# Ordering of the row-form second layer's PSUM writes against the first layer's ReLU reads in the DLRM tower kernel

A Trainium2 kernel in raw Bass, reviewed for correctness before it was run.

## The reference

~~~python
import numpy as np
import jax
import jax.numpy as jnp
def _softmax(x, axis=-1):
    return jax.nn.softmax(x, axis=axis)
def _gelu(x):
    return jax.nn.gelu(x, approximate=True)
def _silu(x):
    return jax.nn.silu(x)
def _sigmoid(x):
    return jax.nn.sigmoid(x)
def _layernorm(x, axis=-1, eps=1e-05):
    m = jnp.mean(x, axis=axis, keepdims=True)
    v = jnp.var(x, axis=axis, keepdims=True)
    return (x - m) / jnp.sqrt(v + eps)
def _scatter_add(tgt, idx, src, axis=0):
    return tgt.at[idx].add(src)
def _segment_sum(src, seg, n):
    return jax.ops.segment_sum(src, seg, n)
kernel_name = 'mk_dlrm_tower_d1_rec_r8_4334e6'
def setup_inputs(seed: int=0):
    np.random.seed(seed)
    _w = jnp.asarray
    def _rec_inputs():
        import jax
        import jax.numpy as jnp
        _tk = jax.random.key(seed)
        dense_ctx = jax.random.normal(jax.random.fold_in(_tk, 190), (512, 16), jnp.float32)
        ids = jnp.stack([jax.random.randint(jax.random.fold_in(_tk, 200 + f), (512,), 0, v, jnp.int32) for f, v in enumerate([125000, 12500, 12500, 1250, 12500, 1000, 12500, 1250, 1250, 12500, 1000, 12500, 1000, 1250, 12500, 1250, 1250, 1250, 1250, 12500, 1250, 1250, 1250, 1000, 1000, 1000, 1250])], axis=1)
        tbl_0 = 0.05 * jax.random.normal(jax.random.fold_in(_tk, 500 + 0), (125000, 128), jnp.float32)
        tbl_1 = 0.05 * jax.random.normal(jax.random.fold_in(_tk, 500 + 1), (12500, 128), jnp.float32)
        tbl_2 = 0.05 * jax.random.normal(jax.random.fold_in(_tk, 500 + 2), (12500, 128), jnp.float32)
        tbl_3 = 0.05 * jax.random.normal(jax.random.fold_in(_tk, 500 + 3), (1250, 128), jnp.float32)
        tbl_4 = 0.05 * jax.random.normal(jax.random.fold_in(_tk, 500 + 4), (12500, 128), jnp.float32)
        tbl_5 = 0.05 * jax.random.normal(jax.random.fold_in(_tk, 500 + 5), (1000, 128), jnp.float32)
        tbl_6 = 0.05 * jax.random.normal(jax.random.fold_in(_tk, 500 + 6), (12500, 128), jnp.float32)
        tbl_7 = 0.05 * jax.random.normal(jax.random.fold_in(_tk, 500 + 7), (1250, 128), jnp.float32)
        tbl_8 = 0.05 * jax.random.normal(jax.random.fold_in(_tk, 500 + 8), (1250, 128), jnp.float32)
        tbl_9 = 0.05 * jax.random.normal(jax.random.fold_in(_tk, 500 + 9), (12500, 128), jnp.float32)
        tbl_10 = 0.05 * jax.random.normal(jax.random.fold_in(_tk, 500 + 10), (1000, 128), jnp.float32)
        tbl_11 = 0.05 * jax.random.normal(jax.random.fold_in(_tk, 500 + 11), (12500, 128), jnp.float32)
        tbl_12 = 0.05 * jax.random.normal(jax.random.fold_in(_tk, 500 + 12), (1000, 128), jnp.float32)
        tbl_13 = 0.05 * jax.random.normal(jax.random.fold_in(_tk, 500 + 13), (1250, 128), jnp.float32)
        tbl_14 = 0.05 * jax.random.normal(jax.random.fold_in(_tk, 500 + 14), (12500, 128), jnp.float32)
        tbl_15 = 0.05 * jax.random.normal(jax.random.fold_in(_tk, 500 + 15), (1250, 128), jnp.float32)
        tbl_16 = 0.05 * jax.random.normal(jax.random.fold_in(_tk, 500 + 16), (1250, 128), jnp.float32)
        tbl_17 = 0.05 * jax.random.normal(jax.random.fold_in(_tk, 500 + 17), (1250, 128), jnp.float32)
        tbl_18 = 0.05 * jax.random.normal(jax.random.fold_in(_tk, 500 + 18), (1250, 128), jnp.float32)
        tbl_19 = 0.05 * jax.random.normal(jax.random.fold_in(_tk, 500 + 19), (12500, 128), jnp.float32)
        tbl_20 = 0.05 * jax.random.normal(jax.random.fold_in(_tk, 500 + 20), (1250, 128), jnp.float32)
        tbl_21 = 0.05 * jax.random.normal(jax.random.fold_in(_tk, 500 + 21), (1250, 128), jnp.float32)
        tbl_22 = 0.05 * jax.random.normal(jax.random.fold_in(_tk, 500 + 22), (1250, 128), jnp.float32)
        tbl_23 = 0.05 * jax.random.normal(jax.random.fold_in(_tk, 500 + 23), (1000, 128), jnp.float32)
        tbl_24 = 0.05 * jax.random.normal(jax.random.fold_in(_tk, 500 + 24), (1000, 128), jnp.float32)
        tbl_25 = 0.05 * jax.random.normal(jax.random.fold_in(_tk, 500 + 25), (1000, 128), jnp.float32)
        tbl_26 = 0.05 * jax.random.normal(jax.random.fold_in(_tk, 500 + 26), (1250, 128), jnp.float32)
        _rk = jax.random.fold_in(_tk, 7)
        W_top1 = 0.0521996 * jax.random.normal(jax.random.fold_in(_tk, 801), (367, 512), jnp.float32)
        W_top2 = 0.0441942 * jax.random.normal(jax.random.fold_in(_tk, 802), (512, 256), jnp.float32)
        W_top3 = 0.0625 * jax.random.normal(jax.random.fold_in(_tk, 803), (256, 1), jnp.float32)
        b_top1 = jnp.zeros((512,), jnp.float32)
        b_top2 = jnp.zeros((256,), jnp.float32)
        return (dense_ctx, ids, tbl_0, tbl_1, tbl_2, tbl_3, tbl_4, tbl_5, tbl_6, tbl_7, tbl_8, tbl_9, tbl_10, tbl_11, tbl_12, tbl_13, tbl_14, tbl_15, tbl_16, tbl_17, tbl_18, tbl_19, tbl_20, tbl_21, tbl_22, tbl_23, tbl_24, tbl_25, tbl_26, W_top1, b_top1, W_top2, b_top2, W_top3)
    dense_ctx, ids, tbl_0, tbl_1, tbl_2, tbl_3, tbl_4, tbl_5, tbl_6, tbl_7, tbl_8, tbl_9, tbl_10, tbl_11, tbl_12, tbl_13, tbl_14, tbl_15, tbl_16, tbl_17, tbl_18, tbl_19, tbl_20, tbl_21, tbl_22, tbl_23, tbl_24, tbl_25, tbl_26, W_top1, b_top1, W_top2, b_top2, W_top3 = _rec_inputs()
    def _L0_rec_setup():
        import jax, jax.numpy as jnp
        import numpy as np
        NUM_FEATURES = 27
        EMBED_DIM = 128
        BATCH = 4096
        key = jax.random.key(seed)
        inputs = jax.random.normal(key, (BATCH, NUM_FEATURES, EMBED_DIM), dtype=jnp.float32)
        return {'inputs': inputs}
    _L0_rec_all = _L0_rec_setup()
    _L0_rec_in = {k: v for k, v in _L0_rec_all.items() if k in ()}
    del _L0_rec_all
    return {'dense_ctx': dense_ctx, 'ids': ids, 'tbl_0': tbl_0, 'tbl_1': tbl_1, 'tbl_2': tbl_2, 'tbl_3': tbl_3, 'tbl_4': tbl_4, 'tbl_5': tbl_5, 'tbl_6': tbl_6, 'tbl_7': tbl_7, 'tbl_8': tbl_8, 'tbl_9': tbl_9, 'tbl_10': tbl_10, 'tbl_11': tbl_11, 'tbl_12': tbl_12, 'tbl_13': tbl_13, 'tbl_14': tbl_14, 'tbl_15': tbl_15, 'tbl_16': tbl_16, 'tbl_17': tbl_17, 'tbl_18': tbl_18, 'tbl_19': tbl_19, 'tbl_20': tbl_20, 'tbl_21': tbl_21, 'tbl_22': tbl_22, 'tbl_23': tbl_23, 'tbl_24': tbl_24, 'tbl_25': tbl_25, 'tbl_26': tbl_26, 'W_top1': W_top1, 'b_top1': b_top1, 'W_top2': W_top2, 'b_top2': b_top2, 'W_top3': W_top3}
def reference(dense_ctx, ids, tbl_0, tbl_1, tbl_2, tbl_3, tbl_4, tbl_5, tbl_6, tbl_7, tbl_8, tbl_9, tbl_10, tbl_11, tbl_12, tbl_13, tbl_14, tbl_15, tbl_16, tbl_17, tbl_18, tbl_19, tbl_20, tbl_21, tbl_22, tbl_23, tbl_24, tbl_25, tbl_26, W_top1, b_top1, W_top2, b_top2, W_top3):
    import jax
    import jax.numpy as jnp
    def _L0_rec_ref(inputs):
        import jax, jax.numpy as jnp
        import numpy as np
        NUM_FEATURES = 27
        EMBED_DIM = 128
        BATCH = 4096
        interactions = jnp.einsum('bnd,bmd->bnm', inputs, inputs)
        n = inputs.shape[1]
        i, j = jnp.triu_indices(n, k=1)
        return interactions[:, i, j]
    e = jnp.stack([tbl_0[ids[:, 0]], tbl_1[ids[:, 1]], tbl_2[ids[:, 2]], tbl_3[ids[:, 3]], tbl_4[ids[:, 4]], tbl_5[ids[:, 5]], tbl_6[ids[:, 6]], tbl_7[ids[:, 7]], tbl_8[ids[:, 8]], tbl_9[ids[:, 9]], tbl_10[ids[:, 10]], tbl_11[ids[:, 11]], tbl_12[ids[:, 12]], tbl_13[ids[:, 13]], tbl_14[ids[:, 14]], tbl_15[ids[:, 15]], tbl_16[ids[:, 16]], tbl_17[ids[:, 17]], tbl_18[ids[:, 18]], tbl_19[ids[:, 19]], tbl_20[ids[:, 20]], tbl_21[ids[:, 21]], tbl_22[ids[:, 22]], tbl_23[ids[:, 23]], tbl_24[ids[:, 24]], tbl_25[ids[:, 25]], tbl_26[ids[:, 26]]], axis=1)
    z = _L0_rec_ref(e)
    z = z.reshape(z.shape[0], -1)
    h = jnp.concatenate([z, dense_ctx], axis=1)
    h = jnp.maximum(h @ W_top1 + b_top1, 0.0)
    h = jnp.maximum(h @ W_top2 + b_top2, 0.0)
    y = h @ W_top3
    return y
_drawn_inputs = setup_inputs
def setup_inputs(seed=0):
    import zlib
    import numpy as np
    out = dict(_drawn_inputs(seed))
    spreads = {'b_top1': (0.0, 0.1), 'b_top2': (0.0, 0.1)}
    factors = {}
    for name, (base, spread) in spreads.items():
        noise = np.random.default_rng([zlib.crc32(name.encode()), seed]).standard_normal(out[name].shape)
        drawn = base * np.exp(spread * noise) if base else spread * noise
        out[name] = jnp.asarray(drawn.astype(out[name].dtype))
    for name, factor in factors.items():
        out[name] = (out[name] * factor).astype(out[name].dtype)
    return out
~~~

## The kernel before

This version failed with a data race:

~~~text
PsumBankConflict: PSUM bank conflict (core 0): PE WRITE(psH) and the earlier DVE READ(psH) both use PSUM bank 6, partitions 0-31, and nothing orders them: the earlier instruction is DVE instruction #63 and engine PE is only synchronized with DVE instructions through #62. Two engines may not access one 2048-byte PSUM bank within the same 32-partition quadrant at the same time, reads included and whether or not their bytes overlap (here partitions 0-127 on DVE and 0-127 on PE): the bank is one single-ported RAM per partition and the hardware does not arbitrate. On trn2 the NEFF runs to completion and NRT reports TRAINIUM_NC_ERROR_TYPE_PSUM_COLLISION (NRT_EXEC_COMPLETED_WITH_ERR, code 1004), a colliding read can return corrupted data and a colliding Activation or DVE write is mostly dropped; measured for every pairing of a PE write, an Activation read or write and a DVE read or write in one block, clean across quadrants and across banks. Order the two with a semaphore wait, or put them on different banks. (neuron-cc's scheduler fences such pairs, in a pass concourse does not run; Tile serializes the accesses to each PSUM bank.)
[cut]
~~~

~~~python
import concourse.bass as bass
from concourse import mybir
from contextlib import ExitStack
def dlrm_tower(nc, dense_rows, ids, picked_ids, gathered_tables, picked_tables,
               w1_chunks, b1_cols, w2, b2_cols, b2_row, w3_cols, w3_row, out):
    fp32 = mybir.dt.float32
    fp32r = mybir.dt.float32r
    i32 = mybir.dt.int32
    ALU = mybir.AluOpType
    ACT = mybir.ActivationFunctionType
    P = 128
    FG = len(gathered_tables) - LATE
    FP, B = picked_ids.shape
    F = FG + FP
    D = gathered_tables[0].shape[1]
    T = B // P
    S = 2
    G = P // S
    H = 4 // S
    R = P // H
    Q = S * H
    GH = G // H
    QUADS = []
    TILE_QUADS = []
    for t in range(T):
        features = FG + (LATE if t == 0 else 0)
        QUADS += [(t, list(range(f, min(f + 4, features)))) for f in range(0, features, 4)]
        TILE_QUADS.append(len(QUADS))
    NQ = len(QUADS)
    def looked_up(k):
        return slice(P if k >= FP - LATE else 0, B)
    def how_many(k):
        return B - looked_up(k).start
    GB = 16 // S
    GU = 2 * GB
    U = GH // GU
    DN = dense_rows.shape[0]
    NC = len(CHUNKS)
    PAIR_ROWS = [sum(end - first for step, offset, first, end in chunk) for chunk in CHUNKS]
    DENSE_IN = 2
    DH = DN // DENSE_IN
    ROWS = [n + (DH if c < DENSE_IN else 0) for c, n in enumerate(PAIR_ROWS)]
    N1 = w2.shape[0] // P
    N2 = w2.shape[1] // P
    ORDER = [0, 2, 1, 3]
    V = P
    CH = [t.shape[0] // V for t in picked_tables]
    CM = max(CH)
    WARM_UP = 14
    BY_ACT = [2 if chunks == min(CH) and k > 0 else 3 for k, chunks in enumerate(CH)]
    HOT_SPLIT = 3
    TABLES = 3
    RING = 10
    DUE = [1, 2, 3, 4, 5, 6, 7, 8, 9]
    PROGRESS_AT = [0, 0, 0, 0, 1, 2, 3, 4, 5, 7, 8, 9, 10, 12, 13, 14, 15, 16, 17, 18, 20,
                   21, 22, 23, 24, 25, 26, 27, 28, 29, 30, 31, 32, 33, 34, 35, 36, 37, 38, 39, 40,
                   42, 43, 44, 45, 47, 48, 49, 51, 52, 53, 54, 56, 56, 58, 58, 60, 61, 62, 63, 64, 66]
    DURING_PICKS = len(DUE)
    BY_CHUNK = (0, T - 1)
    L1_SIGNALS = [0, N1, N1 + 2, N1 + 4]
    SP_READS = [(0, 1), (0, 1, 2), (0, 1, 2), (0,)]
    ACT_READS = [(2,), (), (), (1,)]
    POOL_READS = (2,)
    ctx = ExitStack()
    with ctx:
        def sb(name, shape, dt=fp32):
            return ctx.enter_context(nc.sbuf_tensor(name, shape, dt))
        def pb(name, shape, dt=fp32):
            return ctx.enter_context(nc.psum_tensor(name, shape, dt))
        def sem(name):
            return ctx.enter_context(nc.semaphore(name))
        ids_sb = sb("ids_sb", [P, T * FG + LATE], i32)
        pick_ids = sb("pick_ids", [V, TABLES, B], i32)
        row_int = sb("row_int", [V, 2, CM], i32)
        row_no = sb("row_no", [V, 2, CM])
        table = sb("table", [V, TABLES, CM, D])
        parts = sb("parts", [V, 2, 2, CM, D], fp32r)
        hot = sb("hot", [V, 2, CM, B], fp32r)
        ident = sb("ident", [P, P])
        rows = sb("rows", [P, RING, 4, D])
        ET = sb("ET", [P, T, G, F, S])
        gram = sb("gram", [P, 2, S, F, GH])
        zT = sb("zT", [P, T, NC, P])
        w1_sb = sb("w1_sb", [P, NC, N1 * P])
        w2_sb = sb("w2_sb", [P, N1, N2 * P])
        w3_sb = sb("w3_sb", [P, N2])
        b1_sb = sb("b1_sb", [P, N1])
        b2_sb = sb("b2_sb", [P, N2])
        h1 = sb("h1", [P, 2, N1, P])
        h2 = sb("h2", [P, N2, P])
        b2_rows = sb("b2_rows", [P, N2 * P])
        w3_rows = sb("w3_rows", [P, N2 * P])
        h2_rows = sb("h2_rows", [P, N2 * P])
        y_cols = sb("y_cols", [P, T - 1])
        y_rows = sb("y_rows", [T - 1, P])
        y_sb = table[0:1, 0, 0, 0:P]
        psT = pb("psT", [P, 2, 4, P])
        psG = pb("psG", [P, 2, 2, 512])
        psH = pb("psH", [P, 2, 4, P])
        def h1_psum(t, n):
            return psG[:, n // 2, n % 2, 0:P] if t in BY_CHUNK else psH[:, n // 2, n % 2, :]
        def h2_rows_psum(t):
            return (psT[:, 0, 0:2, :] if t == 2 else psH[:, 0, 2:4, :]).rearrange("p n s -> p (n s)")
        def last_h2_psum(n):
            return psH[:, n, 2, :]
        y_psum = psH[0:1, 0, 3, :]
        y_rows_psum = psT[0:T - 1, 1, 0, :]
        def picked_psum(k):
            if k == FP - 2:
                return psH[:, 0, 0:T - 1, :].rearrange("p t s -> p (t s)")
            return psG[:, 0, 0, 0:B - P] if k == FP - 1 else psG[:, k % 2, 0, :]
        psN = psH[:, 1, 0, 0:2 * CM].rearrange("p (x c) -> p x c", x=2)
        grams = nc.dram_tensor("pair_grams", (T, S, G, F * GH), fp32, kind="Internal").ap()
        ids_in = sem("ids_in")
        banks_zero = sem("banks_zero")
        ident_zero = sem("ident_zero")
        ident_ready = sem("ident_ready")
        w1_in = sem("w1_in")
        w2_in = sem("w2_in")
        small_in = sem("small_in")
        dense_in = sem("dense_in")
        gathered = [sem(f"gathered_{n}") for n in range(NQ)]
        pick_ids_in = [sem(f"pick_ids_in_{k}") for k in range(FP)]
        row_int_ready = sem("row_int_ready")
        row_no_ready = sem("row_no_ready")
        table_in = [sem(f"table_in_{k}") for k in range(FP)]
        distance_ready = sem("distance_ready")
        last_hot_ready = sem("last_hot_ready")
        hot_ready = sem("hot_ready")
        high_ready = sem("high_ready")
        first_half_ready = sem("first_half_ready")
        low_ready = sem("low_ready")
        filled = sem("filled")
        picked = sem("picked")
        progress = sem("progress")
        picked_out = sem("picked_out")
        et_dve = sem("et_dve")
        et_act = sem("et_act")
        multiplied = [sem(f"multiplied_{h}") for h in range(H)]
        gram_dve = sem("gram_dve")
        gram_act = sem("gram_act")
        gram_out = [sem(f"gram_out_{t}") for t in range(T)]
        chunk_in = [[sem(f"chunk_in_{t}_{c}") for c in range(NC)] for t in range(T)]
        l1_done = sem("l1_done")
        l2_done = sem("l2_done")
        l3_done = sem("l3_done")
        h1_dve = sem("h1_dve")
        h1_act = sem("h1_act")
        rows_added = sem("rows_added")
        y_cols_ready = sem("y_cols_ready")
        y_turned = sem("y_turned")
        y_rows_ready = sem("y_rows_ready")
        h2_dve = sem("h2_dve")
        h2_act = sem("h2_act")
        y_ready = sem("y_ready")
        out_done = sem("out_done")
        def write_gram(eng, t, s):
            eng.dma_start(grams[t, s, :, :], gram[s:P:S, t % 2, s, :, :].rearrange("q j g -> q (j g)")
                          ).then_inc(gram_out[t], 16)
        def wait_written(eng, t):
            eng.wait_ge(gram_out[t], 16 * S)
        def read_pairs(eng, t, c):
            r = 0
            for step, offset, first, end in CHUNKS[c]:
                n = end - first
                src = grams[t, :, :, :].rearrange("s (h i) x -> (s h) (i x)", h=H)
                src = src[:, 0:step * GH * end].rearrange("q (m k g) -> k m q g", k=step, g=GH)
                eng.dma_start(zT[r:r + n, t, c, :].rearrange("r (q g) -> r q g", q=Q),
                              src[offset, first:end, :, :]).then_inc(chunk_in[t][c], 16)
                r += n
        def row_number(k, c):
            return row_no[:, int(CH[k] != min(CH)), c:c + 1]
        BY_DVE = [n >= DURING_PICKS and n % 2 == 0 for n in range(NQ)]
        def wait_copied(eng, n):
            if sum(BY_DVE[:n]):
                eng.wait_ge(et_dve, sum(BY_DVE[:n]))
            if n - sum(BY_DVE[:n]):
                eng.wait_ge(et_act, n - sum(BY_DVE[:n]))
        def quad_views(n):
            t, fs = QUADS[n]
            return (ET[:, t, :, fs[0]:fs[-1] + 1, :],
                    psT[:, n % 2, 0:len(fs), :].rearrange("d f (s g) -> d g f s", s=S))
        def copied_by_dve(t):
            return U * (t + 1) + (1 if t == T - 1 else 0)
        def unit_pieces(m):
            if m < U * T - 1:
                return [(0, GB, psG[:, m % 2, 0, :]), (GB, GU, psG[:, m % 2, 1, :])]
            return [(0, GB, psG[:, 1, 0, :]), (GB, GB + GB // 2, psG[:, 1, 1, :]),
                    (GB + GB // 2, GU, psT[:, 1, :, :].rearrange("p f s -> p (f s)"))]
        def unit_views(m, piece):
            t, u = divmod(m, U)
            first, end, bank = unit_pieces(m)[piece]
            return (gram[:, t % 2, :, :, GU * u + first:GU * u + end].rearrange("p s j g -> p g j s"),
                    bank[:, 0:S * F * (end - first)].rearrange("p (g j s) -> p g j s", j=F, s=S))
        def units(t):
            return [("unit", U * t + u) for u in range(U)]
        def quads(a, b):
            return [("quad", n) for n in range(a, b)]
        steps = units(0) + [("write", 0), ("prepare", FP - 1), ("pick", FP - 2)] + quads(9, 10) + [("pick", FP - 1)]
        steps += quads(10, 12) + [("read", 0)] + units(1) + [("write", 1), ("layer1", 0)] + quads(12, 13)
        steps += [("layer2", 0)] + units(2) + [("write", 2)] + quads(13, 14) + [("layer1", 1)] + quads(14, 16) + [("layer2_start", 1)] + quads(16, 17) + [("layer2", 1)]
        steps += units(3) + [("write", 3), ("layer1", 2), ("layer2", 2), ("read", T - 1)]
        steps += [("chunk", 0), ("turn", 0), ("chunk", 1), ("chunk", 2), ("relu1", T - 1), ("last_layer2", 0), ("last_layer3", 0)]
        block = ctx.enter_context(nc.Block())
        @block.sync
        def _(sp):
            sp.dma_start(ids_sb[:, :], ids).then_inc(ids_in, 16)
            for k in range(FP):
                if k >= TABLES:
                    sp.wait_ge(hot_ready, 2 * (k - TABLES + 1))
                    sp.wait_ge(last_hot_ready, k - TABLES + 1)
                if k > 0:
                    sp.dma_start(pick_ids[:, k % TABLES, :], picked_ids[k].partition_broadcast(V)
                                 ).then_inc(pick_ids_in[k], 16)
                if k >= TABLES:
                    sp.wait_ge(low_ready, 2 * (k - TABLES + 1))
                sp.dma_start(table[:, k % TABLES, 0:CH[k], :],
                             picked_tables[k].rearrange("(p c) d -> p c d", c=CH[k])).then_inc(table_in[k], 16)
                if k == TABLES - 1:
                    for c in range(DENSE_IN):
                        sp.dma_start(zT[PAIR_ROWS[c]:ROWS[c], :, c, :],
                                     dense_rows[DH * c:DH * (c + 1), :].rearrange("k (t p) -> k t p", p=P)).then_inc(dense_in, 16)
                    sp.dma_start(b1_sb[:, :], b1_cols).then_inc(small_in, 16)
                    sp.dma_start(b2_sb[:, :], b2_cols).then_inc(small_in, 16)
                    sp.dma_start(w3_sb[:, :], w3_cols).then_inc(small_in, 16)
                    sp.dma_start(b2_rows[:, :], b2_row.partition_broadcast(P)).then_inc(small_in, 16)
                    sp.dma_start(w3_rows[:, :], w3_row.partition_broadcast(P)).then_inc(small_in, 16)
            sp.wait_ge(hot_ready, 2 * (FP - 1))
            sp.dma_start(w1_sb[:, :, :], w1_chunks).then_inc(w1_in, 16)
            for t in range(T):
                sp.wait_ge(gram_dve, copied_by_dve(t))
                sp.wait_ge(gram_act, U * (t + 1))
                write_gram(sp, t, 0)
                wait_written(sp, t)
                for c in SP_READS[t]:
                    read_pairs(sp, t, c)
                if t == 0:
                    sp.dma_start(w2_sb[:, :, :], w2.rearrange("(k p) n -> p k n", p=P)).then_inc(w2_in, 16)
            sp.wait_ge(y_rows_ready, 1)
            sp.dma_start(out[0:B - P, :].rearrange("(t p) o -> t (p o)", p=P), y_rows[:, :]).then_inc(out_done, 16)
            sp.wait_ge(y_ready, 1)
            sp.dma_start(out[B - P:B, :].rearrange("p o -> o p"), y_sb).then_inc(out_done, 16)
            sp.wait_ge(out_done, 32)
        @block.gpsimd
        def _(pool):
            pool.memset(ident[:, :], 0.0).then_inc(ident_zero, 1)
            pool.wait_ge(ident_zero, 1)
            pool.affine_select(out=ident[:, :], in_=ident[:, :], compare_op=ALU.not_equal, fill=1.0, base=0,
                               pattern=[[-1, P]], channel_multiplier=1).then_inc(ident_ready, 1)
            for x, chunks in enumerate((min(CH), max(CH))):
                pool.iota(row_int[:, x, :], pattern=[[1, CM]], base=0, channel_multiplier=chunks
                          ).then_inc(row_int_ready, 1)
            pool.wait_ge(row_int_ready, 2)
            pool.wait_ge(ids_in, 16)
            number = 0
            for n in range(NQ):
                t, fs = QUADS[n]
                if n >= RING:
                    pool.wait_ge(filled, n - RING + 1)
                for x, f in enumerate(fs):
                    if PROGRESS_AT[number] > 0:
                        pool.wait_ge(progress, PROGRESS_AT[number])
                    pool.indirect_dma_start(
                        out=rows[:, n % RING, x, :], out_offset=None, in_=gathered_tables[f],
                        in_offset=bass.IndirectOffsetOnAxis(ap=ids_sb[:, number:number + 1], axis=0),
                    ).then_inc(gathered[n], 16)
                    number += 1
            wait_written(pool, T - 1)
            for c in POOL_READS:
                read_pairs(pool, T - 1, c)
        @block.tensor
        def _(pe):
            def transposes(n):
                fs = QUADS[n][1]
                pe.wait_ge(gathered[n], 16 * len(fs))
                if n >= 2:
                    wait_copied(pe, n - 1)
                for x, f in enumerate(fs):
                    last = pe.transpose(psT[:, n % 2, x, :], rows[:, n % RING, x, :], ident[:, :])
                last.then_inc(filled, 1)
            def pick(k):
                if k == FP - 1:
                    pe.wait_ge(gram_dve, 1)
                elif k >= 2:
                    pe.wait_ge(picked_out, k - 1)
                for x, ready in enumerate((high_ready, low_ready)):
                    if k == 0 and x == 0:
                        pe.wait_ge(first_half_ready, 1)
                    elif x == 0:
                        pe.wait_ge(ready, k + 1)
                    for c in range(CH[k]):
                        if x == 1 and c in (0, CH[k] // 2):
                            pe.wait_ge(ready, 2 * k + (1 if c == 0 else 2))
                        if k == 0 and x == 0 and c == CH[k] // 2:
                            pe.wait_ge(high_ready, 1)
                        if x == 0:
                            if c in (0, HOT_SPLIT):
                                pe.wait_ge(hot_ready, 2 * k + (1 if c == 0 else 2))
                            elif c == CH[k] - BY_ACT[k]:
                                pe.wait_ge(last_hot_ready, k + 1)
                        last = pe.matmul(picked_psum(k), parts[:, k % 2, x, c, :], hot[:, k % 2, c, looked_up(k)],
                                         start=x == 0 and c == 0, stop=x == 1 and c == CH[k] - 1)
                        if c == CH[k] // 2 - 1 or c == CH[k] - 1 - x:
                            last.then_inc(progress, 1)
                last.then_inc(picked, 1)
            def product_unit(m):
                t, u = divmod(m, U)
                if u == 0:
                    wait_copied(pe, TILE_QUADS[t])
                if m == 0:
                    pe.wait_ge(picked_out, FP - LATE)
                    pe.wait_ge(banks_zero, 1)
                if m == U:
                    pe.wait_ge(picked_out, FP)
                for piece, (first, end, bank) in enumerate(unit_pieces(m)):
                    if m >= 2 and piece < 2:
                        pe.wait_ge(gram_act if piece else gram_dve, m - 1)
                    for x in range(end - first):
                        for h in range(H):
                            group = ET[:, t, GH * h + GU * u + first + x, :, :].rearrange("d f s -> d (f s)")
                            last = pe.matmul(bank[R * h:R * h + S * F, S * F * x:S * F * (x + 1)],
                                             group, group, start=True, stop=True)
                            if x == end - first - 1:
                                last.then_inc(multiplied[h], 1)
                            if x == GB // 2 - 1 and h == H - 1 and piece < 2 and end - first == GB:
                                last.then_inc(progress, 1)
            def layer1(t):
                for c in range(NC):
                    pe.wait_ge(chunk_in[t][c], 16 * len(CHUNKS[c]))
                if t == 1:
                    pe.wait_ge(rows_added, 1)
                if t == 2:
                    pe.wait_ge(rows_added, 2)
                for n in range(N1):
                    for c in range(NC):
                        last = pe.matmul(h1_psum(t, n), w1_sb[0:ROWS[c], c, P * n:P * (n + 1)],
                                         zT[0:ROWS[c], t, c, :], start=c == 0, stop=c == NC - 1)
                        if c == 0:
                            last.then_inc(progress, 1)
                    if n % 2 == 1:
                        last.then_inc(l1_done, 1)
            def layer1_chunk(t, c):
                products = U * (T if t == T - 1 else 2)
                if c == 0 and t == 0:
                    pe.wait_ge(w1_in, 16)
                    pe.wait_ge(dense_in, 16 * DENSE_IN)
                pe.wait_ge(chunk_in[t][c], 16 * len(CHUNKS[c]))
                for n in ORDER if c == NC - 1 else range(N1):
                    if c == 0:
                        pe.wait_ge(gram_act if n % 2 else gram_dve, products - 1 + n // 2)
                    last = pe.matmul(h1_psum(t, n), w1_sb[0:ROWS[c], c, P * n:P * (n + 1)],
                                     zT[0:ROWS[c], t, c, :], start=c == 0, stop=c == NC - 1)
                    if c == NC - 1:
                        last.then_inc(l1_done, 1)
                    elif n == N1 - 1:
                        last.then_inc(progress, 1)
            def layer2_rows(t, inputs):
                if t == 0:
                    pe.wait_ge(w2_in, 16)
                if t == 2:
                    pe.wait_ge(gram_dve, copied_by_dve(T - 1))
                for k in inputs:
                    if k in (0, 1):
                        pe.wait_ge(h1_dve, 2 * t + 1 + k % 2)
                    else:
                        pe.wait_ge(h1_act, 2 * t + 1 + k % 2)
                    last = pe.matmul(h2_rows_psum(t), h1[:, t % 2, k, :], w2_sb[:, k, :], start=k == 0, stop=k == N1 - 1)
                    if k == N1 - 1:
                        last.then_inc(l2_done, 1)
                    elif k != 1:
                        last.then_inc(progress, 1)
            def last_layer2():
                for n in range(N2):
                    for k in ORDER:
                        if n == 0:
                            pe.wait_ge(h1_dve if k < 2 else h1_act, 2 * (T - 1) + 1 + k % 2)
                        last = pe.matmul(last_h2_psum(n), w2_sb[:, k, P * n:P * (n + 1)], h1[:, (T - 1) % 2, k, :],
                                         start=k == ORDER[0], stop=k == ORDER[-1])
                    last.then_inc(l2_done, 1)
            def last_layer3():
                for k in range(N2):
                    pe.wait_ge(h2_act if k else h2_dve, 1)
                    last = pe.matmul(y_psum, w3_sb[:, k:k + 1], h2[:, k, :], start=k == 0, stop=k == N2 - 1)
                last.then_inc(l3_done, 1)
            def turn_y():
                pe.wait_ge(y_cols_ready, T - 1)
                pe.transpose(y_rows_psum, y_cols[:, :], ident[:, :]).then_inc(y_turned, 1)
            pe.wait_ge(ident_ready, 1)
            for x in range(WARM_UP):
                pe.matmul(psH[:, 0, 0, :], ident[:, :], ident[:, :], start=True, stop=True)
            for x in range(FP - LATE):
                pick(x)
                for n in range(DURING_PICKS):
                    if DUE[n] == x:
                        transposes(n)
            for step, x in steps:
                if step == "pick":
                    pick(x)
                elif step == "unit":
                    product_unit(x)
                elif step == "quad":
                    transposes(x)
                elif step == "layer1" and x in BY_CHUNK:
                    for c in range(NC):
                        layer1_chunk(x, c)
                elif step == "layer1":
                    layer1(x)
                elif step == "layer2_start":
                    layer2_rows(x, range(N1 // 2))
                elif step == "layer2":
                    layer2_rows(x, range(N1 // 2 if x == 1 else 0, N1))
                elif step == "turn":
                    turn_y()
                elif step == "last_layer2":
                    last_layer2()
                elif step == "last_layer3":
                    pe.wait_ge(small_in, 80)
                    last_layer3()
                elif step == "chunk":
                    layer1_chunk(T - 1, x)
        @block.vector
        def _(dve):
            def quad_copy(n):
                if BY_DVE[n]:
                    dve.wait_ge(filled, n + 1)
                    dve.tensor_copy(*quad_views(n)).then_inc(et_dve, 1)
            def make_hot(k):
                dve.wait_ge(pick_ids_in[k], 16)
                if k >= 2:
                    dve.wait_ge(picked, k - 1)
                own = CH[k] - BY_ACT[k]
                for first, end in ((0, HOT_SPLIT), (HOT_SPLIT, own)):
                    shape = [V, end - first, how_many(k)]
                    numbers = psN[:, int(CH[k] != min(CH)), first:end]
                    dve.tensor_tensor(hot[:, k % 2, first:end, looked_up(k)], pick_ids[:, k % TABLES, looked_up(k)].unsqueeze(1).to_broadcast(shape),
                                      numbers.unsqueeze(2).to_broadcast(shape), ALU.is_equal).then_inc(hot_ready, 1)
            def split_low(k):
                dve.wait_ge(high_ready, k + 1)
                half = CH[k] // 2
                for first, end in ((0, half), (half, CH[k])):
                    dve.tensor_tensor(parts[:, k % 2, 1, first:end, :], table[:, k % TABLES, first:end, :],
                                      parts[:, k % 2, 0, first:end, :], ALU.subtract).then_inc(low_ready, 1)
            def unit_copies(m):
                if m // U >= 2:
                    wait_written(dve, m // U - 2)
                for h in range(H):
                    dve.wait_ge(multiplied[h], 2 * m + 1)
                dve.tensor_copy(*unit_views(m, 0)).then_inc(gram_dve, 1)
                if m == U * T - 1:
                    for h in range(H):
                        dve.wait_ge(multiplied[h], 2 * m + 3)
                    dve.tensor_copy(*unit_views(m, 2)).then_inc(gram_dve, 1)
            def relu1(t):
                for n in range(2):
                    dve.wait_ge(l1_done, L1_SIGNALS[t] + 1 + (2 * n if t in BY_CHUNK else 0))
                    dve.tensor_scalar(h1[:, t % 2, n, :], h1_psum(t, n), b1_sb[:, n:n + 1], 0.0, ALU.add, ALU.max
                                      ).then_inc(h1_dve, 1)
            def finish_rows(t):
                dve.wait_ge(l2_done, t + 1)
                if t > 0:
                    dve.wait_ge(y_cols_ready, t)
                dve.tensor_tensor(h2_rows[:, :], h2_rows_psum(t), b2_rows[:, :], ALU.add).then_inc(rows_added, 1)
                dve.wait_ge(rows_added, t + 1)
                dve.scalar_tensor_tensor(h2_rows[:, :], h2_rows[:, :], 0.0, w3_rows[:, :], ALU.max, ALU.mult,
                                         accum_out=y_cols[:, t:t + 1]).then_inc(y_cols_ready, 1)
            def take_rows():
                dve.wait_ge(y_turned, 1)
                dve.tensor_copy(y_rows[:, :], y_rows_psum).then_inc(y_rows_ready, 1)
            def last_relu2():
                dve.wait_ge(l2_done, T)
                dve.tensor_scalar(h2[:, 0, :], last_h2_psum(0), b2_sb[:, 0:1], 0.0, ALU.add, ALU.max).then_inc(h2_dve, 1)
            def take_y():
                dve.wait_ge(l3_done, 1)
                dve.tensor_copy(y_sb, y_psum).then_inc(y_ready, 1)
            dve.memset(psG[:, :, 1, :], 0.0).then_inc(banks_zero, 1)
            dve.wait_ge(row_no_ready, 2)
            for k in range(FP - 1):
                make_hot(k)
                split_low(k)
            dve.wait_ge(small_in, 80)
            for step, x in steps:
                if step == "prepare":
                    make_hot(x)
                    split_low(x)
                elif step == "unit":
                    unit_copies(x)
                elif step == "quad":
                    quad_copy(x)
                elif step in ("layer1", "relu1"):
                    relu1(x)
                elif step == "layer2":
                    finish_rows(x)
                elif step == "turn":
                    take_rows()
                elif step == "last_layer2":
                    last_relu2()
                elif step == "last_layer3":
                    take_y()
        @block.scalar
        def _(act):
            def quad_copy(n):
                if not BY_DVE[n]:
                    act.wait_ge(filled, n + 1)
                    act.copy(*quad_views(n)).then_inc(et_act, 1)
            def pick_copy(k):
                act.wait_ge(picked, k + 1)
                tiles = how_many(k) // P
                act.copy(ET[:, T - tiles:T, :, F - 1 - k, :], picked_psum(k).rearrange("d (t s g) -> d t g s", t=tiles, s=S)
                         ).then_inc(picked_out, 1)
            def split_high(k):
                act.wait_ge(table_in[k], 16)
                if k >= 2:
                    act.wait_ge(picked, k - 1)
                half = CH[k] // 2
                if k == 0:
                    act.copy(parts[:, k % 2, 0, 0:half, :], table[:, k % TABLES, 0:half, :]).then_inc(first_half_ready, 1)
                    act.copy(parts[:, k % 2, 0, half:CH[k], :], table[:, k % TABLES, half:CH[k], :]).then_inc(high_ready, 1)
                else:
                    act.copy(parts[:, k % 2, 0, 0:CH[k], :], table[:, k % TABLES, 0:CH[k], :]).then_inc(high_ready, 1)
            def make_last_hot(k, first=0, end=None):
                act.wait_ge(pick_ids_in[k], 16)
                for c in range(CH[k] - BY_ACT[k], CH[k])[first:end]:
                    act.activation(hot[:, k % 2, c, looked_up(k)], pick_ids[:, k % TABLES, looked_up(k)], ACT.Abs, bias=row_number(k, c),
                                   scale=-1.0).then_inc(distance_ready, 1)
            def finish_last_hot(k):
                act.wait_ge(distance_ready, sum(BY_ACT[:k + 1]))
                last = hot[:, k % 2, CH[k] - BY_ACT[k]:CH[k], looked_up(k)]
                act.activation(last, last, ACT.Relu, bias=1.0, scale=-1.0).then_inc(last_hot_ready, 1)
            def unit_copies(m):
                if m // U >= 2:
                    wait_written(act, m // U - 2)
                for h in range(H):
                    act.wait_ge(multiplied[h], 2 * m + 2)
                act.copy(*unit_views(m, 1)).then_inc(gram_act, 1)
            def write_half(t):
                act.wait_ge(gram_dve, copied_by_dve(t))
                act.wait_ge(gram_act, U * (t + 1))
                write_gram(act, t, 1)
            def read_half(t):
                wait_written(act, t)
                for c in ACT_READS[t]:
                    read_pairs(act, t, c)
            def relu1(t):
                for n in range(2, 4):
                    act.wait_ge(l1_done, L1_SIGNALS[t] + 2 + (2 * (n - 2) if t in BY_CHUNK else 0))
                    act.activation(h1[:, t % 2, n, :], h1_psum(t, n), ACT.Relu, bias=b1_sb[:, n:n + 1]).then_inc(h1_act, 1)
            def last_relu2():
                act.wait_ge(l2_done, T + 1)
                act.activation(h2[:, 1, :], last_h2_psum(1), ACT.Relu, bias=b2_sb[:, 1:2]).then_inc(h2_act, 1)
            act.dma_start(pick_ids[:, 0, :], picked_ids[0].partition_broadcast(V)).then_inc(pick_ids_in[0], 16)
            act.wait_ge(row_int_ready, 2)
            act.copy(row_no[:, :, :], row_int[:, :, :]).then_inc(row_no_ready, 1)
            act.copy(psN, row_int[:, :, :]).then_inc(row_no_ready, 1)
            act.wait_ge(row_no_ready, 2)
            make_last_hot(0, 0, 2)
            split_high(0)
            make_last_hot(0, 2)
            finish_last_hot(0)
            for x in range(FP - LATE):
                split_high(x + 1)
                make_last_hot(x + 1)
                if x + 1 < FP - LATE:
                    finish_last_hot(x + 1)
                pick_copy(x)
                if x + 1 == FP - LATE:
                    finish_last_hot(x + 1)
                for n in range(DURING_PICKS):
                    if DUE[n] == x:
                        quad_copy(n)
            split_high(FP - 1)
            act.wait_ge(small_in, 80)
            for step, x in steps:
                if step == "prepare":
                    make_last_hot(x)
                elif step == "pick":
                    pick_copy(x)
                    if x + 1 < FP:
                        finish_last_hot(x + 1)
                elif step == "unit":
                    unit_copies(x)
                elif step == "quad":
                    quad_copy(x)
                elif step == "write":
                    write_half(x)
                elif step == "read":
                    read_half(x)
                elif step in ("layer1", "relu1"):
                    relu1(x)
                elif step == "last_layer2":
                    last_relu2()
def feature_order(sizes, picked):
    by_size = sorted(range(len(sizes)), key=lambda f: (-sizes[f], f))
    gather, pick = by_size[:-picked], by_size[-picked:]
    return gather, pick[::-1]
def chunk_rows(features, n_dense):
    n = len(features)
    def pair(i, j):
        a, b = sorted((features[i], features[j]))
        return a * n - a * (a + 1) // 2 + b - a - 1
    chunks = [[pair(*divmod(step * m + offset, n)) for step, offset, first, end in chunk for m in range(first, end)]
              for chunk in CHUNKS]
    for c in range(2):
        chunks[c] += [n * (n - 1) // 2 + x for x in range(n_dense // 2 * c, n_dense // 2 * (c + 1))]
    return [c + [-1] * (128 - len(c)) for c in chunks]
PICKED = 12
LATE = 2
CHUNKS = [[(7, 1, 0, 104), (28, 7, 0, 13)], [(7, 2, 0, 104), (28, 7, 13, 26)], [(7, 3, 0, 104), (28, 14, 0, 13)]]
def kernel(**inputs):
    import numpy as np
    import concourse.bacc as bacc
    from concourse.bass_utils import run_bass_kernel_spmd
    def columns(v):
        return np.ascontiguousarray(np.asarray(v).reshape(-1, 128).T)
    ids = np.asarray(inputs["ids"])
    n_dense = inputs["dense_ctx"].shape[1]
    gather, pick = feature_order([inputs[f"tbl_{f}"].shape[0] for f in range(ids.shape[1])], PICKED)
    w1 = np.asarray(inputs["W_top1"])
    w1_chunks = np.zeros((128, len(CHUNKS), w1.shape[1]), w1.dtype)
    for c, chunk in enumerate(chunk_rows(gather + pick[::-1], n_dense)):
        for p, row in enumerate(chunk):
            if row >= 0:
                w1_chunks[p, c] = w1[row]
    gathered = gather + pick[:-1 - LATE:-1]
    arrays = {
        "in_dense": np.ascontiguousarray(np.asarray(inputs["dense_ctx"]).T),
        "in_ids": np.ascontiguousarray(np.concatenate([ids[:128, gathered]] + [ids[b:b + 128, gather] for b in range(128, len(ids), 128)], 1)),
        "in_picked_ids": np.ascontiguousarray(ids[:, pick].T),
        "in_w1": w1_chunks,
        "in_b1": columns(inputs["b_top1"]),
        "in_w2": np.ascontiguousarray(inputs["W_top2"]),
        "in_b2": columns(inputs["b_top2"]),
        "in_b2_row": np.ascontiguousarray(np.asarray(inputs["b_top2"]).reshape(-1)),
        "in_w3": columns(inputs["W_top3"]),
        "in_w3_row": np.ascontiguousarray(np.asarray(inputs["W_top3"]).reshape(-1)),
    }
    for f in gather + pick:
        table = np.asarray(inputs[f"tbl_{f}"])
        if f in pick:
            table = np.concatenate([table, np.zeros((-len(table) % 128, table.shape[1]), table.dtype)])
        arrays[f"in_tbl_{f}"] = np.ascontiguousarray(table)
    nc = bacc.Bacc("TRN2", target_bir_lowering=False, num_devices=1)
    aps = {name: nc.dram_tensor(name, a.shape, mybir.dt.from_np(a.dtype), kind="ExternalInput").ap()
           for name, a in arrays.items()}
    out = nc.dram_tensor("out_y", (ids.shape[0], 1), mybir.dt.float32, kind="ExternalOutput").ap()
    dlrm_tower(nc, aps["in_dense"], aps["in_ids"], aps["in_picked_ids"],
               [aps[f"in_tbl_{f}"] for f in gathered], [aps[f"in_tbl_{f}"] for f in pick],
               aps["in_w1"], aps["in_b1"], aps["in_w2"], aps["in_b2"], aps["in_b2_row"], aps["in_w3"], aps["in_w3_row"], out)
    r = run_bass_kernel_spmd(nc, [arrays], core_ids=[0])
    return r.results[0]["out_y"]
~~~

## The change

The row-form second layer accumulates into PSUM bank 6, which for tile 1 also holds the first two blocks of the first layer's output while VectorE applies the ReLU. TensorE now waits once, before its first matmul of the call, until both VectorE ReLU blocks of that tile are done. The two inputs that ScalarE produces keep their own waits inside the loop. This lets the first half of tile 1's second layer still run ahead of the last group of transposes.

~~~diff
--- before.py
+++ after.py
@@ -358,12 +358,11 @@
                 if t == 0:
                     pe.wait_ge(w2_in, 16)
                 if t == 2:
                     pe.wait_ge(gram_dve, copied_by_dve(T - 1))
+                pe.wait_ge(h1_dve, 2 * (t + 1))
                 for k in inputs:
-                    if k in (0, 1):
-                        pe.wait_ge(h1_dve, 2 * t + 1 + k % 2)
-                    else:
+                    if k >= 2:
                         pe.wait_ge(h1_act, 2 * t + 1 + k % 2)
                     last = pe.matmul(h2_rows_psum(t), h1[:, t % 2, k, :], w2_sb[:, k, :], start=k == 0, stop=k == N1 - 1)
                     if k == N1 - 1:
                         last.then_inc(l2_done, 1)
~~~

## The check

The check is the build for the chip, then a run in the instruction-level simulator with its race detector on. The run must end, and the outputs must be finite and agree with the reference within bounds. The ways it can end:

A. it passes
B. a data race: two accesses to the same memory (SBUF, PSUM or DRAM) that nothing orders, a PSUM bank conflict among them
C. a semaphore race: a wait that different increments can meet, or an increment or clear that is not ordered with a wait and can change what the wait sees
D. deadlock or hang: instructions wait on each other for ever, whether the build finds the cycle, the simulator stops, or the run times out
E. NaN or inf turns up in an output or on the way
F. wrong values: finite, but they differ from the reference by more than the check allows
G. a read of memory that was never written or still holds another tile's data, or an access out of bounds
H. the build refuses the kernel: no space, an operand or instruction that the hardware rules do not allow, or a check of the builder such as low-precision accumulation
I. the chip stops the program with an error

## The review, before the run

**Bank map.** `psT` is 4 KiB per partition (banks 0-1), `psG` 8 KiB (banks 2-5), `psH` 4 KiB (banks 6-7). For tiles 1 and 2, `h1_psum` puts n=0,1 in bank 6 and n=2,3 in bank 7. `h2_rows_psum` is `psH[:, 0, 2:4, :]` (bank 6) for tiles 0 and 1, and `psT` bank 0 for tile 2.

**The reported conflict.** Counted from one, DVE instructions 62 and 63 are tile 1's `relu1` for n=0 and n=1. The old k=0 matmul of `layer2_start` waited for `h1_dve` 3, so only n=0 was covered while n=1 could still read bank 6. Now `pe.wait_ge(h1_dve, 2 * (t + 1))` asks for 4, the increment on instruction 63. ACT's `relu1(1)` reads bank 7 only.

**Can the stronger wait hang?**
- DVE's two ReLUs of tile 1 wait for `l1_done` 5, raised at n=1 of `layer1(1)`, already issued by PE.
- Tile 0 needs `h1_dve` 2, and its ReLUs wait for `l1_done` 1 and 3.
- Tile 2 needs 6, and its ReLUs wait for 7.
- The second call for tile 1 repeats a wait already met. Only DVE increments `h1_dve`, in order.

**Split accumulation.** k=0 starts the group in bank 6. Quad 16 then writes `psT` bank 0, and k=2,3 continue in bank 6. Nothing touches bank 6 in between, so the written bits hold.

**Other users of banks 6 and 7.**
- `pick_copy(10)` reads bank 6; PE waits for `picked_out` 12 at unit 2, before layer 2 of tile 0.
- `layer1(1)` waits for `rows_added` 1 and `layer1(2)` for 2, so the `finish_rows` reads are over.
- `layer1(2)` rewrites bank 7 after `h1_act` 4, taken at k=3 of tile 1.
- `psN` in bank 7 is last read by `make_hot(11)`; pick 11 waits for `hot_ready` 24 before any PE write there.
- `last_layer2` follows `h1_dve` 6 and `h1_act` 6. `y_psum` follows `h2_dve`, the read of bank 6.

**psT.** Each transpose group waits for the copy two groups back. Unit 6 waits for all 17 quads. Tile 2's rows follow that, and `gram_dve` 9 covers unit 7's third piece before `y_rows_psum` reuses bank 1.

**psG.** Units wait for `gram_dve` and `gram_act` at m-1. Chunk 0 of tile 3 waits for 7, 7, 8, 8 across its four banks. Units 4 and 5 follow layer 2 of tile 0, which waited for both ReLU engines.

**Gather pacing.** `progress` reaches 40 after ten picks, 44 after units 0-1, 52 after picks 10-11, 56 after units 2-3, 58 and 60 after tile 0's layers, 64 after units 4-5 and 68 after `layer1(1)`. Quad 16's gathers need at most 66. Quad 13's need 53. The edit changes none of these increments.

**SBUF reuse.** `h1[:, t % 2]` is rewritten only after an `l1_done` issued behind its previous PE readers. `h2_rows` is guarded by `y_cols_ready` and `rows_added`. `gram` is guarded by `wait_written` two tiles back. `y_sb` borrows table slot 0 long after its last reader.

**DMA counts.** Each `gram_out` waits for 32 from two writes, each chunk for 32 from two reads, `small_in` for 80 from five, and `out_done` for 32 from two.

**Shapes and numerics.** The edit moves no data. `w2_sb[:, k, :]` has 256 columns, matching the 256-column PSUM view. Rows that the products leave unwritten hold the memset or earlier full-height results, so the copies read finite data.

**Least trusted place.** The tail after the old stopping point (units 6-7 through `last_layer3`) deserves the least trust, because the earlier run reported nothing beyond it. Every bank handover there has a wait, as listed above.

Chances: A 92%, B 3%, C 1%, D 1%, E 0.5%, F 1.5%, G 0.5%, H 0.3%, I 0.2%.

Forecast: A

## The result

The version passed the check. It also gave the right result on a Trainium2 chip.

## Why

**The old conflict.** The report names "DVE instruction #63" and says "engine PE is only synchronized with DVE instructions through #62". VectorE's instructions, counted from one, run as follows.

- The memset is 1, and the eleven pairs of `make_hot` and `split_low` reach 45.
- Units 0-1 reach 47, the prepare step 51 and quad 10 reaches 52.
- Units 2-3 reach 54, tile 0's ReLUs 56, quad 12 reaches 57, `finish_rows(0)` 59 and units 4-5 reach 61.
- Tile 1's `relu1` is then 62 for n=0 and 63 for n=1.

Instruction 63 reads `psH[:, 0, 1, :]`. The first matmul of `layer2_rows(1, ...)` writes `psH[:, 0, 2:4, :]`. The columns differ but the bank is the same, bank 6. The old wait at k=0 was `2 * t + 1 + k % 2`, which is 3 for t=1, the increment of instruction 62. The old loop did ask for 4, but only at k=1, one matmul too late for the bank.

**Why the new line holds.** `pe.wait_ge(h1_dve, 2 * (t + 1))` stands before the loop and asks for 4. Only VectorE's ReLUs raise `h1_dve`, in queue order, so 4 means instruction 63 has completed. Apart from dropping the loop's own `h1_dve` waits, which it replaces, the line is the only change, and the same check now passes, so the two runs decide this point. The earlier run shows the small slip: one count less, or the same wait one loop trip later, leaves the collision.

**No hang.** In PE's code, `layer1(1)` stands before the new wait, and its n=1 matmul raises `l1_done` to 5. Instruction 63 waits for `L1_SIGNALS[1] + 1`, also 5. Where a VectorE step before it waits on PE's work, that PE code stands earlier. Tile 0 needs 2, fed by `l1_done` 1 and 3, and tile 2 needs 6, fed by `l1_done` 7. Each signal comes from a first layer placed before its wait.

**The ScalarE inputs.** `if k >= 2:` keeps the waits on `h1_act`. ScalarE's ReLUs of tile 1 read bank 7, so they need not finish before bank 6 is written, but they must finish before `h1` blocks 2 and 3 are consumed and before bank 7 is rewritten. Dropping those waits would have let the matmuls read those blocks early; not run.

**The split accumulation.** k=0 and k=1 run in `layer2_start`, quad 16 follows, then k=2 and k=3. Quad 16 writes `psT[:, 0]`, which is bank 0, and no first-in-group write reaches bank 6 in between. The Trainium skill, PSUM page, limits such a clear to one bank, so the partial sum survives. Transposes placed in bank 6 would have cleared the bits there if they carry the first-in-group flag; not run.

**The next owners of the banks.** `layer1(2)` writes both `psH` banks. `pe.wait_ge(rows_added, 2)` covers VectorE's read of tile 1's rows, and the `h1_act` wait for 4 at k=3 covers ScalarE's reads of bank 7. `last_layer2` follows waits for `h1_dve` 6 and `h1_act` 6. `y_psum`, again in bank 6, follows the `h2_dve` wait.

**What is not settled.** The tool text of the earlier run is cut, so whether it held further reports is not known. The pass shows that the check found no fault in the whole kernel, but it does not test each remaining wait for necessity. Any time lost because k=0 can no longer overlap the second ReLU was not measured.

## On a chip

The report argues from which instructions are synchronised, while on the chip a bank collision like this one shows only if the accesses overlap in time, and the Trainium skill's TensorE page says that the array runs at 1.2 or 2.4 GHz depending on recent activity. A simulator pass by itself also leaves open how the chip rounds the `fp32r` operands of the picks, for which nothing is shown. Here the chip run gave the right result.

## The review in hindsight

The review was right. The step that decided it was matching the report to code: "DVE instructions 62 and 63 are tile 1's `relu1` for n=0 and n=1", then "only n=0 was covered while n=1 could still read bank 6". The count is confirmed by the tensor named: instruction 63 reads `psH`, as the report says, whereas the next VectorE instruction, quad 14's copy, reads `psT`.

It then checked the cost of a stronger wait by placing the `l1_done` increments before it in PE's order, which closed the deadlock case. It also checked that quad 16, placed inside the split accumulation, writes bank 0.

Its caution about the tail after the old stopping point was reasonable, and its listed handovers there agree with the waits in the code. No real flaw stands out.

## What to carry to other kernels

When a PSUM bank passes from one engine to another, count the wait against the last access that each other engine makes to that bank, not only against the input of the next matmul; the two can be different instructions of the same queue. Disjoint columns of one bank do not help, as the earlier report states. When a wait is raised or moved earlier to fix this, show that the increment it needs comes from work fed by code placed before the wait. If an accumulation is split around other PE work, check that this work writes another bank.
